# Handover from the attention loop to the MLP phase: placement of the first batches' norm statistics, transposes, scale-shift and up-projection on the vector and tensor engines

A Trainium2 kernel in raw Bass, reviewed for correctness before it was run.

## The reference

~~~python
import numpy as np
import jax
import jax.numpy as jnp
def _softmax(x, axis=-1):
    return jax.nn.softmax(x, axis=axis)
def _gelu(x):
    return jax.nn.gelu(x, approximate=True)
def _silu(x):
    return jax.nn.silu(x)
def _sigmoid(x):
    return jax.nn.sigmoid(x)
def _layernorm(x, axis=-1, eps=1e-05):
    m = jnp.mean(x, axis=axis, keepdims=True)
    v = jnp.var(x, axis=axis, keepdims=True)
    return (x - m) / jnp.sqrt(v + eps)
def _scatter_add(tgt, idx, src, axis=0):
    return tgt.at[idx].add(src)
def _segment_sum(src, seg, n):
    return jax.ops.segment_sum(src, seg, n)
kernel_name = 'mk_lm_tower_d1_tok_ids512_r4_5c5a82'
def setup_inputs(seed: int=0):
    np.random.seed(seed)
    _w = jnp.asarray
    def _rec_inputs():
        import jax
        import jax.numpy as jnp
        _rk = jax.random.key(seed)
        x = jax.random.randint(jax.random.fold_in(_rk, 1), (16, 512), 0, 12564, jnp.int32)
        return x
    x = _rec_inputs()
    def _L0_tok_setup():
        import jax, jax.numpy as jnp
        import numpy as np
        VOCAB = 50257
        PROJ_DIM = 128
        B, S = (8, 1024)
        key = jax.random.key(seed)
        kx, kw = jax.random.split(key)
        x = jax.random.randint(kx, (B, S), 0, VOCAB)
        W = jax.random.normal(kw, (PROJ_DIM, VOCAB), dtype=jnp.float32) * 0.02
        return {'x': x, 'W': W}
    _L0_tok_all = _L0_tok_setup()
    _L0_tok_in = {k: v for k, v in _L0_tok_all.items() if k in ('W',)}
    del _L0_tok_all
    def _L0_attn_setup():
        import jax, jax.numpy as jnp
        import numpy as np
        SQRT_DK = np.sqrt(512.0).astype(np.float32)
        key = jax.random.key(seed)
        k1, k2, k3 = jax.random.split(key, 3)
        x = jax.random.normal(k1, (16, 512, 128), dtype=jnp.float32)
        W1 = jax.random.normal(k2, (128, 10), dtype=jnp.float32) * 0.05
        W2 = jax.random.normal(k3, (10, 128), dtype=jnp.float32) * 0.05
        return {'x': x, 'W1': W1, 'W2': W2}
    _L0_attn_all = _L0_attn_setup()
    _L0_attn_in = {k: v for k, v in _L0_attn_all.items() if k in ('W1', 'W2')}
    del _L0_attn_all
    def _L0_ffn_setup():
        import jax, jax.numpy as jnp
        import numpy as np
        D = 128
        H = 8
        K = 4
        HD = D // H
        def _ln(x, w, b, eps=1e-05):
            m = x.mean(-1, keepdims=True)
            v = ((x - m) ** 2).mean(-1, keepdims=True)
            return (x - m) / jnp.sqrt(v + eps) * w + b
        def _spatial_experts(xn, idx, in_w, in_b, out_w, out_b):
            W = in_w[idx]
            qkv = jnp.einsum('btd,bed->bte', xn, W) + in_b[idx][:, None, :]
            q, k, v = jnp.split(qkv, 3, axis=-1)
            B, T, _ = xn.shape
            q = q.reshape(B, T, H, HD) * HD ** (-0.5)
            k = k.reshape(B, T, H, HD)
            v = v.reshape(B, T, H, HD)
            att = jax.nn.softmax(jnp.einsum('bthd,bshd->bhts', q, k), axis=-1)
            o = jnp.einsum('bhts,bshd->bthd', att, v).reshape(B, T, D)
            return jnp.einsum('btd,bod->bto', o, out_w[idx]) + out_b[idx][:, None, :]
        def _temporal_experts(xt, idx, qw, qb, kw, kb, vw, vb, pw, pb):
            B, T, _ = xt.shape
            q = (jnp.einsum('btd,bod->bto', xt, qw[idx]) + qb[idx][:, None, :]).reshape(B, T, H, HD)
            k = (jnp.einsum('btd,bod->bto', xt, kw[idx]) + kb[idx][:, None, :]).reshape(B, T, H, HD)
            v = (jnp.einsum('btd,bod->bto', xt, vw[idx]) + vb[idx][:, None, :]).reshape(B, T, H, HD)
            logits = jnp.einsum('bthd,bshd->bhts', q, k) * HD ** (-0.5)
            causal = jnp.tril(jnp.ones((T, T), dtype=bool))
            logits = jnp.where(causal, logits, -jnp.inf)
            att = jax.nn.softmax(logits, axis=-1)
            o = jnp.einsum('bhts,bshd->bthd', att, v).reshape(B, T, D)
            o = jnp.einsum('btd,bod->bto', o, pw[idx]) + pb[idx][:, None, :]
            return xt + o
        def _cross_mha(q_in, kv_in, in_w, in_b, out_w, out_b):
            B, T, _ = q_in.shape
            S = kv_in.shape[1]
            Wq, Wk, Wv = (in_w[:D], in_w[D:2 * D], in_w[2 * D:])
            bq, bk, bv = (in_b[:D], in_b[D:2 * D], in_b[2 * D:])
            q = (q_in @ Wq.T + bq).reshape(B, T, H, HD) * HD ** (-0.5)
            k = (kv_in @ Wk.T + bk).reshape(B, S, H, HD)
            v = (kv_in @ Wv.T + bv).reshape(B, S, H, HD)
            att = jax.nn.softmax(jnp.einsum('bthd,bshd->bhts', q, k), axis=-1)
            o = jnp.einsum('bhts,bshd->bthd', att, v).reshape(B, T, D)
            return o @ out_w.T + out_b
        key = jax.random.key(seed)
        ks = iter(jax.random.split(key, 40))
        B, T = (64, 64)
        p = lambda *shape: jax.random.normal(next(ks), shape, dtype=jnp.float32) * 0.02
        inp = {'x': jax.random.normal(next(ks), (B, T, D), dtype=jnp.float32), 'router_w1': p(128, D), 'router_b1': jnp.zeros((128,), jnp.float32), 'router_w2': p(2 * K, 128), 'router_b2': jnp.zeros((2 * K,), jnp.float32), 'norm_s_w': jnp.ones((D,), jnp.float32), 'norm_s_b': jnp.zeros((D,), jnp.float32), 'norm_t_w': jnp.ones((D,), jnp.float32), 'norm_t_b': jnp.zeros((D,), jnp.float32), 'sp_in_w': p(K, 3 * D, D), 'sp_in_b': jnp.zeros((K, 3 * D), jnp.float32), 'sp_out_w': p(K, D, D), 'sp_out_b': jnp.zeros((K, D), jnp.float32), 'tq_w': p(K, D, D), 'tq_b': jnp.zeros((K, D), jnp.float32), 'tk_w': p(K, D, D), 'tk_b': jnp.zeros((K, D), jnp.float32), 'tv_w': p(K, D, D), 'tv_b': jnp.zeros((K, D), jnp.float32), 'tp_w': p(K, D, D), 'tp_b': jnp.zeros((K, D), jnp.float32), 'cross_in_w': p(3 * D, D), 'cross_in_b': jnp.zeros((3 * D,), jnp.float32), 'cross_out_w': p(D, D), 'cross_out_b': jnp.zeros((D,), jnp.float32), 'norm_mlp_w': jnp.ones((D,), jnp.float32), 'norm_mlp_b': jnp.zeros((D,), jnp.float32), 'mlp_w1': p(4 * D, D), 'mlp_b1': jnp.zeros((4 * D,), jnp.float32), 'mlp_w2': p(D, 4 * D), 'mlp_b2': jnp.zeros((D,), jnp.float32)}
        return inp
    _L0_ffn_all = _L0_ffn_setup()
    _L0_ffn_in = {k: v for k, v in _L0_ffn_all.items() if k in ('router_w1', 'router_b1', 'router_w2', 'router_b2', 'norm_s_w', 'norm_s_b', 'norm_t_w', 'norm_t_b', 'sp_in_w', 'sp_in_b', 'sp_out_w', 'sp_out_b', 'tq_w', 'tq_b', 'tk_w', 'tk_b', 'tv_w', 'tv_b', 'tp_w', 'tp_b', 'cross_in_w', 'cross_in_b', 'cross_out_w', 'cross_out_b', 'norm_mlp_w', 'norm_mlp_b', 'mlp_w1', 'mlp_b1', 'mlp_w2', 'mlp_b2')}
    del _L0_ffn_all
    return {'x': x, 'L0_tok_W': _L0_tok_in['W'], 'L0_attn_W1': _L0_attn_in['W1'], 'L0_attn_W2': _L0_attn_in['W2'], 'L0_ffn_router_w1': _L0_ffn_in['router_w1'], 'L0_ffn_router_b1': _L0_ffn_in['router_b1'], 'L0_ffn_router_w2': _L0_ffn_in['router_w2'], 'L0_ffn_router_b2': _L0_ffn_in['router_b2'], 'L0_ffn_norm_s_w': _L0_ffn_in['norm_s_w'], 'L0_ffn_norm_s_b': _L0_ffn_in['norm_s_b'], 'L0_ffn_norm_t_w': _L0_ffn_in['norm_t_w'], 'L0_ffn_norm_t_b': _L0_ffn_in['norm_t_b'], 'L0_ffn_sp_in_w': _L0_ffn_in['sp_in_w'], 'L0_ffn_sp_in_b': _L0_ffn_in['sp_in_b'], 'L0_ffn_sp_out_w': _L0_ffn_in['sp_out_w'], 'L0_ffn_sp_out_b': _L0_ffn_in['sp_out_b'], 'L0_ffn_tq_w': _L0_ffn_in['tq_w'], 'L0_ffn_tq_b': _L0_ffn_in['tq_b'], 'L0_ffn_tk_w': _L0_ffn_in['tk_w'], 'L0_ffn_tk_b': _L0_ffn_in['tk_b'], 'L0_ffn_tv_w': _L0_ffn_in['tv_w'], 'L0_ffn_tv_b': _L0_ffn_in['tv_b'], 'L0_ffn_tp_w': _L0_ffn_in['tp_w'], 'L0_ffn_tp_b': _L0_ffn_in['tp_b'], 'L0_ffn_cross_in_w': _L0_ffn_in['cross_in_w'], 'L0_ffn_cross_in_b': _L0_ffn_in['cross_in_b'], 'L0_ffn_cross_out_w': _L0_ffn_in['cross_out_w'], 'L0_ffn_cross_out_b': _L0_ffn_in['cross_out_b'], 'L0_ffn_norm_mlp_w': _L0_ffn_in['norm_mlp_w'], 'L0_ffn_norm_mlp_b': _L0_ffn_in['norm_mlp_b'], 'L0_ffn_mlp_w1': _L0_ffn_in['mlp_w1'], 'L0_ffn_mlp_b1': _L0_ffn_in['mlp_b1'], 'L0_ffn_mlp_w2': _L0_ffn_in['mlp_w2'], 'L0_ffn_mlp_b2': _L0_ffn_in['mlp_b2']}
def reference(x, L0_tok_W, L0_attn_W1, L0_attn_W2, L0_ffn_router_w1, L0_ffn_router_b1, L0_ffn_router_w2, L0_ffn_router_b2, L0_ffn_norm_s_w, L0_ffn_norm_s_b, L0_ffn_norm_t_w, L0_ffn_norm_t_b, L0_ffn_sp_in_w, L0_ffn_sp_in_b, L0_ffn_sp_out_w, L0_ffn_sp_out_b, L0_ffn_tq_w, L0_ffn_tq_b, L0_ffn_tk_w, L0_ffn_tk_b, L0_ffn_tv_w, L0_ffn_tv_b, L0_ffn_tp_w, L0_ffn_tp_b, L0_ffn_cross_in_w, L0_ffn_cross_in_b, L0_ffn_cross_out_w, L0_ffn_cross_out_b, L0_ffn_norm_mlp_w, L0_ffn_norm_mlp_b, L0_ffn_mlp_w1, L0_ffn_mlp_b1, L0_ffn_mlp_w2, L0_ffn_mlp_b2):
    import jax
    import jax.numpy as jnp
    def _L0_tok_ref(x, W):
        import jax, jax.numpy as jnp
        import numpy as np
        VOCAB = 50257
        PROJ_DIM = 128
        B, S = (8, 1024)
        return jnp.take(W.T, x, axis=0)
    def _L0_attn_ref(x, W1, W2):
        import jax, jax.numpy as jnp
        import numpy as np
        SQRT_DK = np.sqrt(512.0).astype(np.float32)
        B, A, D = x.shape
        left = jnp.einsum('bad,dr->bar', x, W1)
        right = jnp.einsum('rd,bcd->brc', W2, x)
        scores = jnp.einsum('bar,brc->bac', left, right)
        attn = jax.nn.softmax(scores / SQRT_DK, axis=-1)
        out = jnp.einsum('bac,bcd->bad', attn, x)
        return out
    def _L0_ffn_ref(x, router_w1, router_b1, router_w2, router_b2, norm_s_w, norm_s_b, norm_t_w, norm_t_b, sp_in_w, sp_in_b, sp_out_w, sp_out_b, tq_w, tq_b, tk_w, tk_b, tv_w, tv_b, tp_w, tp_b, cross_in_w, cross_in_b, cross_out_w, cross_out_b, norm_mlp_w, norm_mlp_b, mlp_w1, mlp_b1, mlp_w2, mlp_b2):
        import jax, jax.numpy as jnp
        import numpy as np
        D = 128
        H = 8
        K = 4
        HD = D // H
        def _ln(x, w, b, eps=1e-05):
            m = x.mean(-1, keepdims=True)
            v = ((x - m) ** 2).mean(-1, keepdims=True)
            return (x - m) / jnp.sqrt(v + eps) * w + b
        def _spatial_experts(xn, idx, in_w, in_b, out_w, out_b):
            W = in_w[idx]
            qkv = jnp.einsum('btd,bed->bte', xn, W) + in_b[idx][:, None, :]
            q, k, v = jnp.split(qkv, 3, axis=-1)
            B, T, _ = xn.shape
            q = q.reshape(B, T, H, HD) * HD ** (-0.5)
            k = k.reshape(B, T, H, HD)
            v = v.reshape(B, T, H, HD)
            att = jax.nn.softmax(jnp.einsum('bthd,bshd->bhts', q, k), axis=-1)
            o = jnp.einsum('bhts,bshd->bthd', att, v).reshape(B, T, D)
            return jnp.einsum('btd,bod->bto', o, out_w[idx]) + out_b[idx][:, None, :]
        def _temporal_experts(xt, idx, qw, qb, kw, kb, vw, vb, pw, pb):
            B, T, _ = xt.shape
            q = (jnp.einsum('btd,bod->bto', xt, qw[idx]) + qb[idx][:, None, :]).reshape(B, T, H, HD)
            k = (jnp.einsum('btd,bod->bto', xt, kw[idx]) + kb[idx][:, None, :]).reshape(B, T, H, HD)
            v = (jnp.einsum('btd,bod->bto', xt, vw[idx]) + vb[idx][:, None, :]).reshape(B, T, H, HD)
            logits = jnp.einsum('bthd,bshd->bhts', q, k) * HD ** (-0.5)
            causal = jnp.tril(jnp.ones((T, T), dtype=bool))
            logits = jnp.where(causal, logits, -jnp.inf)
            att = jax.nn.softmax(logits, axis=-1)
            o = jnp.einsum('bhts,bshd->bthd', att, v).reshape(B, T, D)
            o = jnp.einsum('btd,bod->bto', o, pw[idx]) + pb[idx][:, None, :]
            return xt + o
        def _cross_mha(q_in, kv_in, in_w, in_b, out_w, out_b):
            B, T, _ = q_in.shape
            S = kv_in.shape[1]
            Wq, Wk, Wv = (in_w[:D], in_w[D:2 * D], in_w[2 * D:])
            bq, bk, bv = (in_b[:D], in_b[D:2 * D], in_b[2 * D:])
            q = (q_in @ Wq.T + bq).reshape(B, T, H, HD) * HD ** (-0.5)
            k = (kv_in @ Wk.T + bk).reshape(B, S, H, HD)
            v = (kv_in @ Wv.T + bv).reshape(B, S, H, HD)
            att = jax.nn.softmax(jnp.einsum('bthd,bshd->bhts', q, k), axis=-1)
            o = jnp.einsum('bhts,bshd->bthd', att, v).reshape(B, T, D)
            return o @ out_w.T + out_b
        pooled = x.mean(axis=1)
        h = jax.nn.gelu(pooled @ router_w1.T + router_b1, approximate=False)
        route = jax.nn.softmax(h @ router_w2.T + router_b2, axis=-1)
        idx_s = jnp.argmax(route[:, :K], axis=-1)
        idx_t = jnp.argmax(route[:, K:], axis=-1)
        xn = _ln(x, norm_s_w, norm_s_b)
        spatial_out = _spatial_experts(xn, idx_s, sp_in_w, sp_in_b, sp_out_w, sp_out_b)
        xt = _ln(x, norm_t_w, norm_t_b)
        temporal_out = _temporal_experts(xt, idx_t, tq_w, tq_b, tk_w, tk_b, tv_w, tv_b, tp_w, tp_b)
        fused = _cross_mha(spatial_out, temporal_out, cross_in_w, cross_in_b, cross_out_w, cross_out_b)
        x = x + fused
        h2 = _ln(x, norm_mlp_w, norm_mlp_b)
        x = x + (jax.nn.gelu(h2 @ mlp_w1.T + mlp_b1, approximate=False) @ mlp_w2.T + mlp_b2)
        return x
    h = _L0_tok_ref(x, L0_tok_W)
    h = h + _L0_attn_ref(_layernorm(h, axis=-1), L0_attn_W1, L0_attn_W2)
    h = h + _L0_ffn_ref(_layernorm(h, axis=-1), L0_ffn_router_w1, L0_ffn_router_b1, L0_ffn_router_w2, L0_ffn_router_b2, L0_ffn_norm_s_w, L0_ffn_norm_s_b, L0_ffn_norm_t_w, L0_ffn_norm_t_b, L0_ffn_sp_in_w, L0_ffn_sp_in_b, L0_ffn_sp_out_w, L0_ffn_sp_out_b, L0_ffn_tq_w, L0_ffn_tq_b, L0_ffn_tk_w, L0_ffn_tk_b, L0_ffn_tv_w, L0_ffn_tv_b, L0_ffn_tp_w, L0_ffn_tp_b, L0_ffn_cross_in_w, L0_ffn_cross_in_b, L0_ffn_cross_out_w, L0_ffn_cross_out_b, L0_ffn_norm_mlp_w, L0_ffn_norm_mlp_b, L0_ffn_mlp_w1, L0_ffn_mlp_b1, L0_ffn_mlp_w2, L0_ffn_mlp_b2)
    return h
_drawn_inputs = setup_inputs
def setup_inputs(seed=0):
    import zlib
    import numpy as np
    out = dict(_drawn_inputs(seed))
    spreads = {'L0_ffn_router_b1': (0.0, 0.8),
     'L0_ffn_router_b2': (0.0, 2.0),
     'L0_ffn_norm_s_w': (1.0, 0.6),
     'L0_ffn_norm_s_b': (0.0, 2.0),
     'L0_ffn_norm_t_w': (1.0, 0.6),
     'L0_ffn_norm_t_b': (0.0, 0.8),
     'L0_ffn_sp_in_b': (0.0, 2.0),
     'L0_ffn_sp_out_b': (0.0, 2.0),
     'L0_ffn_tq_b': (0.0, 2.0),
     'L0_ffn_tk_b': (0.0, 2.0),
     'L0_ffn_tv_b': (0.0, 0.8),
     'L0_ffn_tp_b': (0.0, 0.8),
     'L0_ffn_cross_in_b': (0.0, 0.408),
     'L0_ffn_cross_out_b': (0.0, 0.1),
     'L0_ffn_norm_mlp_w': (1.0, 0.6),
     'L0_ffn_norm_mlp_b': (0.0, 0.8),
     'L0_ffn_mlp_b1': (0.0, 0.302),
     'L0_ffn_mlp_b2': (0.0, 0.1)}
    factors = {'L0_ffn_router_w1': 8.0,
     'L0_ffn_router_w2': 8.0,
     'L0_ffn_sp_in_w': 64.0,
     'L0_ffn_sp_out_w': 64.0,
     'L0_ffn_tq_w': 8.0,
     'L0_ffn_tk_w': 8.0,
     'L0_ffn_tv_w': 8.0,
     'L0_ffn_tp_w': 8.0}
    for name, (base, spread) in spreads.items():
        noise = np.random.default_rng([zlib.crc32(name.encode()), seed]).standard_normal(out[name].shape)
        drawn = base * np.exp(spread * noise) if base else spread * noise
        out[name] = jnp.asarray(drawn.astype(out[name].dtype))
    for name, factor in factors.items():
        out[name] = (out[name] * factor).astype(out[name].dtype)
    return out
~~~

## The kernel before

This version passed the check below.

Parts that the change does not touch are left out, as marked.

~~~python
from contextlib import ExitStack
import concourse.bass as bass
from concourse import mybir
ALU = mybir.AluOpType
ACT = mybir.ActivationFunctionType
AX_X = mybir.AxisListType.X
F32 = mybir.dt.float32
BF16 = mybir.dt.bfloat16
I32 = mybir.dt.int32
U32 = mybir.dt.uint32
P = 128
B, T = 16, 512
NB = T // P
H, HD = 8, 16
K = 4
F = 4 * P
NPART = 3
Q_PARTS = (0, 0, 0, 1, 1, 2)
K_PARTS = (0, 1, 2, 0, 1, 0)
NPROD = len(Q_PARTS)
NEG_STEPS = 4
RA = NPROD * HD
RB = RA + NPART
D1 = 10
KEYS_AT = P // 2
RA1 = P // 2
RB1 = RA1 + NPART
GQ = H // 4
EPS = 1e-5
SCALE = HD ** -0.5
SCALE_D = 512.0 ** -0.5
NEG = -1e30
EXP_AND_LN = 6
GELU_SET = 10
TURN_AT, KEEP_MAXIMA_AT = (19, 6), (18, 5)
PROJECT_AT = (3, 9, 12)
KEPT_AT = (4, 10)
WEIGH_AFTER = 9
VALUES_AT = 16
GROUP_1_AT, GROUP_2_AT = (30, 31), (14, 15)
SWAP_AT, RECIP_AT = 21, 24
OUTPUT_AT, KEEP_AT = 29, 31
PROJECT_PARTS, OUTPUT_PARTS = (1, 1, 4), 2
LAG = 8
TILES = H * NB
EARLY_AT, EARLY_TILES = 27, 10
DVE_LOOP_AT = 2, 8
HALF = TILES // 2
RL, RC, RP = 3, 3, 3
W_Q, W_K, W_V, W_BQ, W_BK, W_BV = 0, P, 2 * P, 3 * P, 3 * P + 1, 3 * P + 2
IN_COLS = W_BV + P
O_W, O_B = 0, P
OUT_COLS = P + 1
DESK = (("qT", "mC", "kT", "vT", "hS", "oT"), ("qC", "mS", "kC", "vC", "hT", "oC"), ("qS", "mT", "kS", "vS", "hC"))
DESK_BATCH = {"qT": 0, "mC": -2, "kT": 0, "vT": 0, "hS": 0, "oT": -1, "qC": -1, "mS": 0, "kC": -1, "vC": -1, "hT": 0,
              "oC": -2, "qS": 1, "mT": 0, "kS": 1, "vS": 1, "hC": -1}
STEADY = (2, B - 1)
LAST = B + 2
# ... lines 59 to 65 left out
DESK_FIRST = desk_count(STEADY[0])
DESK_USES = sum(len(s) for s in DESK)
# ... lines 68 to 98 left out
def program(nc, x_ids, table, w12, router_w1, router_b1, router_w2, router_b2, norms, s_in, s_out, t_in, t_out,
            c_in, c_out, c_bias, mlp_w1, mlp_b1, mlp_w2, mlp_b2, out):
    out_v = out.rearrange("b (n p) d -> b p n d", p=P)
    with ExitStack() as ctx:
        ident = ctx.enter_context(nc.sbuf_tensor("ident", [P, P], F32))
        low = ctx.enter_context(nc.sbuf_tensor("low", [P, 1], F32))
        high = ctx.enter_context(nc.sbuf_tensor("high", [P, 1], F32))
        eps_t = ctx.enter_context(nc.sbuf_tensor("eps_t", [P, NB], F32))
        minus_half = ctx.enter_context(nc.sbuf_tensor("minus_half", [P, NB], F32))
        norm_cols = ctx.enter_context(nc.sbuf_tensor("norm_cols", [P, 6], F32))
        expert = ctx.enter_context(nc.sbuf_tensor("expert", [1, 2 * B], I32))
        X = ctx.enter_context(nc.sbuf_tensor("X", [P, B * NB, P + 2], F32))
        xhatT = ctx.enter_context(nc.sbuf_tensor("xhatT", [P, B, T], F32))
        psum = ctx.enter_context(nc.psum_tensor("psum", [P, 8, 512], F32))
        scrap = ctx.enter_context(nc.sbuf_tensor("scrap", [1, 1], F32))
# ... lines 114 to 133 left out
def embed_and_mix(nc, shared, x_ids, table, w12, router_w1, router_b1, router_w2, router_b2, norms, out_v):
    scrap, ident, low, high, eps_t, minus_half, norm_cols, expert, X, xhatT, psum = shared
    with ExitStack() as ctx:
        def sb(name, shape, dt=F32):
            return ctx.enter_context(nc.sbuf_tensor(name, shape, dt))
        def sem(name):
            return ctx.enter_context(nc.semaphore(name))
# ... lines 141 to 218 left out
        MAXIMA, LR, TURN, POOLED = 4, (5, 7), 6, 7
        LOADS = 6
        HALF_AT = B
        TURN_LAG, PART_LAG, SCORE_LAG = 1, 2, 3
        LATER = ((30, 60), (74, 94), (104, 114)), ((50, 60), (84, 94))
        with nc.Block() as block:
# ... lines 225 to 288 left out
            def _(dve):
                def statistics(source, b, six_ready, stats, mv):
                    for n in range(NB):
                        last = nc.vector.bn_stats(six[:, n, :], source(n))
# ... lines 293 to 330 left out
                def first_norm(b, odd):
                    if isinstance(b, int) and b == HALF_AT + 1:
                        negate(0)
                    if exists(b):
                        dve.wait_ge(got[odd], 64 * pair_of(b, odd) + 64)
                        settle(nc, scrap)
                        statistics(lambda n: tokens(h, b, n), b, six1, stats1, mv)
                    for k in range(2):
                        if exists(b - SCORE_LAG):
# ... lines 340 to 359 left out
                def second_norms(b, odd):
                    if exists(b):
# ... lines 362 to 372 left out
                        settle(nc, scrap)
                        statistics(lambda n: tokens(h, b, n), b, six2, stats2, mv2[:, odd, :, :])
                    if isinstance(b, int) and b == B + 1:
                        dve.wait_ge(pooled_in, B)
# ... lines 377 to 382 left out
                    if exists(b - 1):
# ... lines 384 to 390 left out
                        settle(nc, scrap)
                        statistics(lambda n: xs[:, 1 - odd, n, :], b - 1, six3, stats3, mv3)
                dve.wait_ge(x_kept[0], 8 * B)
                dve.wait_ge(x_kept[1], 8 * B)
# ... lines 395 to 492 left out
            def _(pe):
# ... lines 494 to 561 left out
                def pool_tokens(b, odd):
# ... lines 563 to 566 left out
                    last.then_inc(pooled_in, 1)
                def turn(b, odd):
                    pe.wait_ge(xh_ready, b + 1)
                    at_least(pe, xhatT_kept, b)
# ... lines 571 to 573 left out
                def mix_and_turn(b, odd):
# ... lines 575 to 584 left out
                    if exists(b - 3):
                        turn(b - 3, 1 - odd)
                def route():
                    pe.wait_ge(r_dve, 1)
# ... lines 589 to 598 left out
def attend_and_feed_forward(nc, shared, s_in, s_out, t_in, t_out, c_in, c_out, c_bias, mlp_w1, mlp_b1, mlp_w2, mlp_b2,
                            out_v):
    scrap, ident, low, high, eps_t, minus_half, norm_cols, expert, X, xhatT, psum = shared
    with ExitStack() as ctx:
        def sb(name, shape, dt=F32):
            return ctx.enter_context(nc.sbuf_tensor(name, shape, dt))
        def sem(name):
            return ctx.enter_context(nc.semaphore(name))
        KINDS = "STC"
# ... lines 608 to 691 left out
        TURN, DOWN = (0, 6), (5, 7)
        FIRST_UP = (B + 1, 1)
        LOGITS, SUMS, DESK_BANK = RL, RL + RC, RL + RC + 1
# ... lines 695 to 760 left out
        with nc.Block() as block:
# ... lines 762 to 839 left out
            def _(pool):
# ... lines 841 to 915 left out
                def slot_program(i, slot):
                    (kn, bn), (ka, ba), (kb, bb), (ko, bo) = units(i, slot)
                    if isinstance(i, int) and (i, slot) == FIRST_UP:
                        feed(0, 0)
                        feed(1, 1)
# ... lines 921 to 974 left out
                nc.gpsimd.affine_select(out=causal[:, T - P:T], in_=causal[:, T - P:T], compare_op=ALU.is_ge, fill=NEG,
                                        base=0, pattern=[[-1, P]], channel_multiplier=1).then_inc(masks_made, 1)
                affine(xt, 0, 1, "xt")
                pool.wait_ge(w_fixed, 48)
                whole_loop(pool, slot_program)
                halves_of_pairs(pool, feed, 2, B // 2, B // 2 + 2, 1)
            @block.vector
            def _(dve):
                for k in KINDS:
                    last = nc.vector.memset(ks[k][RA:P, :, :], 1.0)
                last.then_inc(consts, 1)
                def statistics(b):
                    for n in range(NB):
                        last = nc.vector.bn_stats(six[:, n, :], tokens(X, b, n))
                    last.then_inc(six_r, 1)
                    dve.wait_ge(six_r, b + 1)
                    settle(nc, scrap)
                    for n in range(NB):
                        last = nc.vector.bn_aggr(mv[:, n, :], six[:, n, :])
                    last.then_inc(stats, 1)
                def normalise(b, odd):
                    dve.wait_ge(stats, b + 1)
                    dve.wait_ge(root, b + 1)
                    at_least(dve, turned, b - 1)
                    for n in range(NB):
                        last = nc.vector.tensor_scalar(xs[odd][:, n, :], tokens(X, b, n), mv[:, n, 0:1], rstd[:, n:n + 1],
                                                       ALU.subtract, ALU.mult)
                    last.then_inc(normed, 1)
                def finish(b, odd):
                    dve.wait_ge(down_done, b + 1)
                    dve.wait_ge(base_b, b + 1)
                    at_least(dve, stored[odd], 16 * pair_of(b, odd))
                    nc.vector.tensor_tensor(y[odd], base, psum[:, DOWN[odd], :]
                                            .rearrange("p (n d) -> p n d", n=NB), ALU.add).then_inc(y_ready, 1)
                def scale_shift(b, odd):
                    dve.wait_ge(turned, b + 1)
                    at_least(dve, up_done, F // P * (b - 1))
                    nc.vector.tensor_scalar(hT[odd], psum[:, TURN[odd], :], norm_cols[:, 4:5], norm_cols[:, 5:6],
                                            ALU.mult, ALU.add).then_inc(hT_ready, 1)
                def stages(b, odd):
                    if exists(b):
                        normalise(b, odd)
                    if exists(b - 1):
                        scale_shift(b - 1, 1 - odd)
                    if exists(b + 1):
                        statistics(b + 1)
                    if exists(b - 3):
                        finish(b - 3, 1 - odd)
                def reduce(kind, b, n):
                    u = unit_no(kind, b)
                    dve.wait_ge(scored, TILES * u + n + 1)
                    tile = psum[:, ring_place(kind, b, n, RL), :]
                    if kind == "T":
                        dve.sem_inc(scored_seen, 1)
                        last_key = P * (n % NB + 1)
                        nc.vector.tensor_tensor_reduce(tile[:, 0:last_key], tile[:, 0:last_key],
                                                       causal[:, T - last_key:T], 1.0, NEG, ALU.add, ALU.max,
                                                       mx[kind][:, n:n + 1]).then_inc(reduced, 1)
                    else:
                        nc.vector.tensor_reduce(mx[kind][:, n:n + 1], tile, AX_X, ALU.max, negate=True).then_inc(reduced, 1)
                def keep_maxima(kind, b, half):
                    if not exists(b):
                        return
                    u = unit_no(kind, b)
                    use = desk_use("hm"[half] + kind, b)
                    dve.wait_ge(desk_full, use + 1)
                    at_least(dve, neg_step[half], NEG_STEPS * u)
                    nc.vector.tensor_scalar(ng[:, half, :], desk[0:HALF, 0:P], -1.0 if kind == "T" else 1.0, None, ALU.mult)\
                        .then_inc(desk_free, 1)
                def values(kind, b):
                    if not exists(b):
                        return
                    dve.wait_ge(desk_full, desk_use("v" + kind, b) + 1)
                    if not isinstance(b, int) or b >= 1:
                        dve.wait_ge(summed, 8 * (unit_no(kind, b - 1) + 1))
                    for g in range(GQ):
                        last = nc.vector.tensor_tensor(
                            va[kind][:, :, g, :, HD * g:HD * g + HD],
                            desk.rearrange("p (n g j d) -> p n g j d", n=NB, g=GQ, j=4)[:, :, g],
                            w_in[kind][:, W_BV + 64 * g:W_BV + 64 * g + 64].rearrange("p (j d) -> p j d", j=4)
                            .unsqueeze(1).broadcast_to([P, NB, 4, HD]), ALU.add)
                        if g == 0:
                            last.then_inc(v_ready[kind], 1)
                        else:
                            last.then_inc(desk_free, 1)
                def swap(kind, b):
                    u = unit_no(kind, b)
                    dve.wait_ge(s_merged, u + 1)
                    at_least(dve, recip, u)
                    settle(nc, scrap)
                    nc.vector.stream_shuffle(s_right[:], s_all[:], mask=list(range(HD, 32)) + list(range(HD)))\
                        .then_inc(swapped, 1)
                def slot_program(i, slot, first, end):
                    (kn, bn), (ka, ba), (kb, bb), (ko, bo) = units(i, slot)
                    for n in range(first, end):
                        if isinstance(i, int) and (i, slot) == FIRST_UP and n == 0:
                            statistics(0)
                            stages(0, 0)
                            normalise(1, 1)
                            scale_shift(0, 0)
                        if exists(ba):
                            reduce(ka, ba, n)
                        if n == KEEP_MAXIMA_AT[0]:
                            keep_maxima(ka, ba, 0)
                        if n == KEEP_MAXIMA_AT[1]:
                            keep_maxima(kb, bb, 1)
                        if n == VALUES_AT:
                            values(kn, bn)
                        if exists(bo):
                            if n == SWAP_AT:
                                swap(ko, bo)
                            if n == KEEP_AT and ko == "T":
                                at = desk_use("oT", bo)
                                dve.wait_ge(desk_full, at + 1)
                                dve.wait_ge(affine_done, input_no("xres", bo) + 1)
                                if not isinstance(bo, int) or bo >= 1:
                                    dve.wait_ge(desk_full, desk_use("vC", bo - 1) + 1)
                                nc.vector.scalar_tensor_tensor(out=t_outT[:], in0=desk, scalar=w_out["T"][:, O_B:O_B + 1],
                                                               in1=xres[:], op0=ALU.add, op1=ALU.add)\
                                    .then_inc(desk_free, 1)
                            if n == KEEP_AT and ko == "C":
                                dve.wait_ge(desk_full, desk_use("oC", bo) + 1)
                                dve.wait_ge(x_biased, bo + 1)
                                xb = X[:, bass.ds(NB * bo, NB), 0:P]
                                nc.vector.tensor_tensor(xb, xb, desk.rearrange("p (n d) -> p n d", n=NB), ALU.add)\
                                    .then_inc(desk_free, 1)
                dve.wait_ge(ones_in, 1)
                values("S", 0)
                dve.wait_ge(folded, 1)
                nc.vector.tensor_copy(folds[:, :, 0:P], psum[:, LOGITS, :].rearrange("p (k n) -> p k n", k=K))\
                    .then_inc(fold_kept, 1)
                dve.wait_ge(w_fixed, 48)
                nc.vector.tensor_scalar(folds[:, :, P], psum[:, LOGITS + 1, 0:K], w_in["C"][:, W_BQ:W_BQ + 1], None, ALU.add)\
                    .then_inc(fold_kept, 1)
                dve.wait_ge(masks_made, 1)
                whole_loop_from(dve, slot_program, *DVE_LOOP_AT)
                statistics(2)
                halves_of_pairs(dve, stages, 2, B // 2 - 1, B // 2 + 2, 1)
            @block.scalar
            def _(act):
                def project(kind, b, c):
                    if not exists(b):
                        return
                    n = 2 * unit_no(kind, b) + c
                    act.wait_ge(desk_full, desk_use("qk"[c] + kind, b) + 1)
                    at_least(act, rem_done, n - 1)
                    shift = w_fold[:, P:P + 1] if kind == "C" and c == 0 else w_in[kind][:, W_BQ + c:W_BQ + c + 1]
                    nc.scalar.activation(f32[c][:], desk, ACT.Identity, bias=shift)\
                        .then_inc(desk_free, 1)
                def exponential(kind, b, n):
                    u = unit_no(kind, b)
                    t0 = first_key(kind, n)
                    act.wait_ge(logits_in, TILES * u + n + 1)
                    if n % 4 == 0:
                        at_least(act, summed, 8 * u + n // 4 - RP + 1)
                    nc.scalar.activation(probs[:, group_place(kind, b, n // 4), n % 4, t0:T], psum[:, LOGITS + ring_place(kind, b, n, RC), t0:T], ACT.Exp,
                                         scale=SCALE).then_inc(exped, 1)
                def second_group(kind, b, step):
                    u = unit_no(kind, b)
                    if step == 0:
                        act.wait_ge(summed, 8 * u + 8)
                        at_least(act, u_merged, u)
                        nc.scalar.activation(s_high[:], sums, ACT.Ln, bias=high[:], scale=low[:])
                    else:
                        nc.scalar.activation(u_high[:], sums, ACT.Copy, scale=high[:]).then_inc(high_out, 1)
                def first_group(kind, b, step):
                    u = unit_no(kind, b)
                    if step == 0:
                        act.wait_ge(summed, 8 * u + 4)
                        at_least(act, swapped, u)
                        nc.scalar.activation(s_all[:], sums, ACT.Ln, bias=low[:], scale=high[:])
                    else:
                        at_least(act, o_ready, u)
                        nc.scalar.activation(u_all[:], sums, ACT.Copy, scale=low[:]).then_inc(low_out, 1)
                def reciprocal(kind, b):
                    u = unit_no(kind, b)
                    act.wait_ge(swapped, u + 1)
                    at_least(act, o_ready, u)
                    nc.scalar.activation(s_recip[:], s_right[:], ACT.Exp, scale=-1.0).then_inc(recip, 1)
                def slot_program(i, slot):
                    (kn, bn), (ka, ba), (kb, bb), (ko, bo) = units(i, slot)
                    for n in range(TILES):
                        if n in GROUP_2_AT and exists(bo):
                            second_group(ko, bo, GROUP_2_AT.index(n))
                        if n == RECIP_AT and exists(bo):
                            reciprocal(ko, bo)
                        for c in range(2):
                            if n == KEPT_AT[c]:
                                project(kn, bn, c)
                        if n in GROUP_1_AT and exists(bb):
                            first_group(kb, bb, GROUP_1_AT.index(n))
                        if n < LAG and exists(bo):
                            exponential(ko, bo, TILES - LAG + n)
                        if n >= LAG and exists(bb) and not issued_early(kb, bb, n - LAG):
                            exponential(kb, bb, n - LAG)
                        for m in early_tiles(i, slot, n):
                            exponential(ka, ba, m)
                nc.scalar.add_instruction(mybir.InstLoadActFuncSet(
                    name=nc.get_next_instruction_name(), engine=mybir.EngineType.Activation, ins=[], outs=[],
                    act_func_set_id=EXP_AND_LN))
                project("S", 0, 0)
                project("S", 0, 1)
                whole_loop(act, slot_program)
                nc.scalar.add_instruction(mybir.InstLoadActFuncSet(
                    name=nc.get_next_instruction_name(), engine=mybir.EngineType.Activation, ins=[], outs=[],
                    act_func_set_id=GELU_SET))
                act.wait_ge(loaded, 64)
                def gelu(b, odd):
                    at_least(act, down_done, b - 1)
                    for f in range(F // P):
                        act.wait_ge(up_done, F // P * b + f + 1)
                        nc.scalar.activation(gT[odd][:, f, :], psum[:, 1 + f, :], ACT.Gelu, bias=b1[:, f:f + 1])\
                            .then_inc(gelu_done, 1)
                halves_of_pairs(act, gelu, 1, B // 2, B // 2)
            @block.tensor
            def _(pe):
                def turn(b, odd):
                    pe.wait_ge(normed, b + 1)
                    at_least(pe, hT_ready, b - 1)
                    for n in range(NB):
                        last = nc.tensor.transpose(psum[:, TURN[odd], P * n:P * n + P], xs[odd][:, n, :], ident[:])
                    last.then_inc(turned, 1)
                def up(b, odd):
                    if isinstance(b, int) and b == 0:
                        pe.wait_ge(loaded, 64)
                    pe.wait_ge(hT_ready, b + 1)
                    for f in range(F // P):
                        at_least(pe, gelu_done, F // P * (b - 1) + f + 1)
                        nc.tensor.matmul(psum[:, 1 + f, :], w1[:, P * f:P * f + P], hT[odd], start=True, stop=True)\
                            .then_inc(up_done, 1)
                def down(b, odd):
                    pe.wait_ge(gelu_done, F // P * b + F // P)
                    at_least(pe, y_ready, b - 1)
                    for n in range(NB):
                        for f in range(F // P):
                            last = nc.tensor.matmul(psum[:, DOWN[odd], P * n:P * n + P], gT[odd][:, f, P * n:P * n + P],
                                                    w2[:, f, :], start=(f == 0), stop=(f == F // P - 1))
                    last.then_inc(down_done, 1)
                def stages(b, odd):
                    if exists(b):
                        turn(b, odd)
                    if exists(b - 1):
                        up(b - 1, 1 - odd)
                    if exists(b - 2):
                        down(b - 2, odd)
# ... lines 1220 to 1233 left out
                        elif c == 0:
                            pe.wait_ge(win_in[kind], 16 * b + 16)
                            pe.wait_ge(affine_done, input_no({"S": "xn", "T": "xt"}[kind], b) + 1)
                    width = T // PROJECT_PARTS[c]
                    at = slice(width * part, width * part + width)
                    if c < 2:
                        last = nc.tensor.matmul(desk[:, at], weight[:, P * c:P * c + P], source[:, at],
                                                start=True, stop=True)
                    else:
                        for n in range(width // P * part, width // P * (part + 1)):
                            last = nc.tensor.matmul(desk[:, P * n:P * n + P], source[:, P * n:P * n + P],
                                                    w_in[kind][:, W_V:W_V + P], start=True, stop=True)
                    if part == PROJECT_PARTS[c] - 1:
                        last.then_inc(desk_full, 1)
                def score(kind, b, n):
                    u = unit_no(kind, b)
                    if n == 0:
                        pe.wait_ge(stack_in[kind], 16 * 2 * NPROD * (b + 1))
                    at_least(pe, reduced, TILES * u + n - RL + 1)
                    hd, tb = n // NB, n % NB
                    keys = P * (tb + 1) if kind == "T" else T
                    nc.tensor.matmul(psum[:, ring_place(kind, b, n, RL), 0:keys], qs[kind][0:RA, hd, P * tb:P * tb + P],
                                     ks[kind][0:RA, hd, 0:keys], start=True, stop=True).then_inc(scored, 1)
                def turn_maxima(kind, b, half):
                    if not exists(b):
                        return
                    pe.wait_ge(reduced, TILES * unit_no(kind, b) + HALF * (half + 1))
                    at_least(pe, desk_free, desk_use("hm"[half] + kind, b))
                    nc.tensor.transpose(desk[0:HALF, 0:P], mx[kind][:, HALF * half:HALF * half + HALF], ident[:])\
                        .then_inc(desk_full, 1)
                def logits(kind, b, n):
                    u = unit_no(kind, b)
                    if n % HALF == 0:
                        pe.wait_ge(rows_in[n // HALF][kind], 16 * NPART * (b + 1))
                    at_least(pe, exped, TILES * u + n - RC + 1)
                    hd, s, t0 = n // 16 * 4 + n % 4, n // 4 % NB, first_key(kind, n)
                    bank = LOGITS + ring_place(kind, b, n, RC)
                    nc.tensor.matmul(psum[:, bank, t0:T], ks[kind][0:RB, hd, P * s:P * s + P],
                                     qs[kind][0:RB, hd, t0:T], start=True, stop=True).then_inc(logits_in, 1)
                def weigh(kind, b, q):
                    u = unit_no(kind, b)
                    g, s = q // NB, q % NB
                    if kind == "T":
                        pe.wait_ge(cut, 2 * NB * b + q + 1)
                    else:
                        pe.wait_ge(exped, TILES * u + 4 * q + 4)
                    if q == 0:
                        pe.wait_ge(v_ready[kind], b + 1)
                        pe.wait_ge(desk_free, desk_use("v" + kind, b) + 1)
                        at_least(pe, high_out, u)
                    if q == NB:
                        pe.wait_ge(low_out, u + 1)
                    t0 = first_key(kind, 4 * q)
                    for j in range(4):
                        last = nc.tensor.matmul(sums[32 * j:32 * j + 32, t0:T], va[kind][:, s, g, j, :],
                                                probs[:, group_place(kind, b, q), j, t0:T], start=(s == 0),
                                                stop=(kind == "T" or s == NB - 1), skip_group_check=(kind == "T"))
                    last.then_inc(summed, 1)
                def output(kind, b, part):
                    u = unit_no(kind, b)
                    if part == 0:
                        pe.wait_ge(o_ready, u + 1)
                        pe.wait_ge(desk_free, desk_use("o" + kind, b))
                        if kind != "C":
                            pe.wait_ge(wout_in, 16 * b + 16)
                    width = T // OUTPUT_PARTS
                    at = slice(width * part, width * part + width)
                    if kind == "C":
                        for n in range(width // P * part, width // P * (part + 1)):
                            last = nc.tensor.matmul(desk[:, P * n:P * n + P], oT[:, P * n:P * n + P],
                                                    w_out[kind][:, O_W:O_W + P], start=True, stop=True)
                    else:
                        last = nc.tensor.matmul(desk[:, at], w_out[kind][:, O_W:O_W + P], oT[:, at],
                                                start=True, stop=True)
                    if part == OUTPUT_PARTS - 1:
                        last.then_inc(desk_full, 1)
                def slot_program(i, slot):
                    (kn, bn), (ka, ba), (kb, bb), (ko, bo) = units(i, slot)
                    for n in range(TILES):
                        if n == TURN_AT[0]:
                            turn_maxima(ka, ba, 0)
                        if n == TURN_AT[1]:
                            turn_maxima(kb, bb, 1)
                        for c in range(3):
                            if 0 <= n - PROJECT_AT[c] < PROJECT_PARTS[c]:
                                project(kn, bn, c, n - PROJECT_AT[c])
                        if n < LAG and exists(bo):
                            logits(ko, bo, TILES - LAG + n)
                        if n >= LAG and exists(bb) and not issued_early(kb, bb, n - LAG):
                            logits(kb, bb, n - LAG)
                        for m in early_tiles(i, slot, n):
                            logits(ka, ba, m)
                        q, rest = divmod(n - LAG - WEIGH_AFTER, 4)
                        if rest == 0 and q < 0 and exists(bo):
                            weigh(ko, bo, q + 8)
                        if rest == 0 and q >= 0 and exists(bb):
                            weigh(kb, bb, q)
                        if exists(ba):
                            score(ka, ba, n)
                        if isinstance(i, int) and (i, slot) == FIRST_UP and n == OUTPUT_AT:
                            turn(0, 0)
                            up(0, 0)
                        if 0 <= n - OUTPUT_AT < OUTPUT_PARTS and exists(bo) and ko != "S":
                            output(ko, bo, n - OUTPUT_AT)
                for c in range(3):
                    for part in range(PROJECT_PARTS[c]):
                        project("S", 0, c, part)
                pe.wait_ge(ones_in, 1)
                pe.wait_ge(consts, 1)
                pe.wait_ge(w_fixed, 48)
                pe.wait_ge(s_outs_in, 16)
                for e in range(K):
                    nc.tensor.matmul(psum[:, LOGITS, P * e:P * e + P], s_outs[:, e, 0:P], w_in["C"][:, W_Q:W_Q + P],
                                     start=True, stop=True)
                for e in range(K):
                    last = nc.tensor.matmul(psum[:, LOGITS + 1, e:e + 1], w_in["C"][:, W_Q:W_Q + P], s_outs[:, e, P:P + 1],
                                            start=True, stop=True)
                last.then_inc(folded, 1)
                pe.wait_ge(fold_kept, 2)
                whole_loop(pe, slot_program)
                turn(1, 1)
                pe.wait_ge(desk_free, desk_use("oC", B - 1) + 1)
                halves_of_pairs(pe, stages, 2, B // 2, B // 2 + 1, 1)
def kernel(**inputs):
    import numpy as np
    from concourse import bacc
    from concourse.bass_utils import run_bass_kernel_spmd
    a = {k.removeprefix("L0_").removeprefix("ffn_"): np.asarray(v) for k, v in inputs.items()}
    rows = np.arange(P).reshape(GQ, 4, HD).transpose(1, 0, 2).reshape(P)
    mixed = np.arange(P).reshape(H, HD).T.reshape(P)
    def columns(*parts):
        return np.concatenate([p if p.ndim == 2 else p[:, None] for p in parts], axis=1)
    def spread(row):
        return np.broadcast_to(row, (P, P))
    def pack_in(wq, wk, wv, bq, bk, bv):
        return columns(wq[mixed].T, wk[mixed].T, wv.T, bq[mixed], bk[mixed], spread(bv))
    def thirds(w):
        return w[0:P], w[P:2 * P], w[2 * P:3 * P]
    w12 = np.zeros((P, P), np.float32)
    for g in range(NPROD):
        w12[:, D1 * g:D1 * g + D1] = a["attn_W1"]
        w12[:, KEYS_AT + D1 * g:KEYS_AT + D1 * g + D1] = a["attn_W2"].T
    given = {
        "x_ids": np.asarray(a["x"]).reshape(B * NB, P).T,
        "table": a["tok_W"].T,
        "w12": w12,
        "router_w1": a["router_w1"].T,
        "router_b1": a["router_b1"][:, None],
        "router_w2": a["router_w2"].T,
        "router_b2": np.broadcast_to(a["router_b2"], (B, 2 * K)),
        "norms": columns(a["norm_s_w"], a["norm_s_b"], a["norm_t_w"], a["norm_t_b"], a["norm_mlp_w"], a["norm_mlp_b"]),
        "s_in": np.stack([pack_in(*thirds(a["sp_in_w"][k]), *thirds(a["sp_in_b"][k])) for k in range(K)]),
        "s_out": np.stack([columns(a["sp_out_w"][k][:, rows], a["sp_out_b"][k]) for k in range(K)]),
        "t_in": np.stack([pack_in(a["tq_w"][k], a["tk_w"][k], a["tv_w"][k], a["tq_b"][k], a["tk_b"][k], a["tv_b"][k])
                          for k in range(K)]),
        "t_out": np.stack([columns(a["tp_w"][k].T[rows], a["tp_b"][k]) for k in range(K)]),
        "c_in": pack_in(*thirds(a["cross_in_w"]), *thirds(a["cross_in_b"])),
        "c_out": columns(a["cross_out_w"].T[rows], a["cross_out_b"]),
        "c_bias": spread(a["cross_out_b"]),
        "mlp_w1": a["mlp_w1"].T,
        "mlp_b1": a["mlp_b1"].reshape(F // P, P).T,
        "mlp_w2": a["mlp_w2"].T.reshape(F // P, P, P).transpose(1, 0, 2),
        "mlp_b2": spread(a["mlp_b2"]),
    }
    nc = bacc.Bacc("TRN2", target_bir_lowering=False, num_devices=1)
    arrays, args = {}, []
    for name, value in given.items():
        arrays[f"in_{name}"] = np.ascontiguousarray(value)
        args.append(nc.dram_tensor(f"in_{name}", value.shape, mybir.dt.from_np(value.dtype), kind="ExternalInput").ap())
    args.append(nc.dram_tensor("out_0", (B, T, P), F32, kind="ExternalOutput").ap())
    program(nc, *args)
    r = run_bass_kernel_spmd(nc, [arrays], core_ids=[0])
    return r.results[0]["out_0"]
~~~

## The change

The change takes the first MLP batch's transpose, scale-shift and up-projection out of the final attention slot, so that the vector engine no longer stalls there until the tensor engine reaches tile 29. In their place the vector engine computes batch 2's statistics, whose inputs are long finished. The tensor engine starts the MLP pipeline after its loop with `stages(0, 0)` and `stages(1, 1)`, and the vector engine answers with `scale_shift(0, 0)` after its own loop.

~~~diff
--- before.py
+++ after.py
@@ -1070,9 +1070,9 @@
                         if isinstance(i, int) and (i, slot) == FIRST_UP and n == 0:
                             statistics(0)
                             stages(0, 0)
                             normalise(1, 1)
-                            scale_shift(0, 0)
+                            statistics(2)
                         if exists(ba):
                             reduce(ka, ba, n)
                         if n == KEEP_MAXIMA_AT[0]:
                             keep_maxima(ka, ba, 0)
@@ -1107,9 +1107,9 @@
                 nc.vector.tensor_scalar(folds[:, :, P], psum[:, LOGITS + 1, 0:K], w_in["C"][:, W_BQ:W_BQ + 1], None, ALU.add)\
                     .then_inc(fold_kept, 1)
                 dve.wait_ge(masks_made, 1)
                 whole_loop_from(dve, slot_program, *DVE_LOOP_AT)
-                statistics(2)
+                scale_shift(0, 0)
                 halves_of_pairs(dve, stages, 2, B // 2 - 1, B // 2 + 2, 1)
             @block.scalar
             def _(act):
                 def project(kind, b, c):
@@ -1329,11 +1329,8 @@
                         if rest == 0 and q >= 0 and exists(bb):
                             weigh(kb, bb, q)
                         if exists(ba):
                             score(ka, ba, n)
-                        if isinstance(i, int) and (i, slot) == FIRST_UP and n == OUTPUT_AT:
-                            turn(0, 0)
-                            up(0, 0)
                         if 0 <= n - OUTPUT_AT < OUTPUT_PARTS and exists(bo) and ko != "S":
                             output(ko, bo, n - OUTPUT_AT)
                 for c in range(3):
                     for part in range(PROJECT_PARTS[c]):
@@ -1350,9 +1347,10 @@
                                             start=True, stop=True)
                 last.then_inc(folded, 1)
                 pe.wait_ge(fold_kept, 2)
                 whole_loop(pe, slot_program)
-                turn(1, 1)
+                stages(0, 0)
+                stages(1, 1)
                 pe.wait_ge(desk_free, desk_use("oC", B - 1) + 1)
                 halves_of_pairs(pe, stages, 2, B // 2, B // 2 + 1, 1)
 def kernel(**inputs):
     import numpy as np
~~~

## The check

The check is the build for the chip, then a run in the instruction-level simulator with its race detector on. The run must end, and the outputs must be finite and agree with the reference within bounds. The ways it can end:

A. it passes
B. a data race: two accesses to the same memory (SBUF, PSUM or DRAM) that nothing orders, a PSUM bank conflict among them
C. a semaphore race: a wait that different increments can meet, or an increment or clear that is not ordered with a wait and can change what the wait sees
D. deadlock or hang: instructions wait on each other for ever, whether the build finds the cycle, the simulator stops, or the run times out
E. NaN or inf turns up in an output or on the way
F. wrong values: finite, but they differ from the reference by more than the check allows
G. a read of memory that was never written or still holds another tile's data, or an access out of bounds
H. the build refuses the kernel: no space, an operand or instruction that the hardware rules do not allow, or a check of the builder such as low-precision accumulation
I. the chip stops the program with an error

## The review, before the run

**Which units are live at the changed place.** `FIRST_UP` is trip 17, slot 1. From `DESK_BATCH`, the only unit still existing there is the output unit C of batch 15. In slot 2 of that trip no unit exists. The code that moved past the loop therefore moves past the tail of C 15 only.

**Order and counts.**
- Vector engine before: statistics 0, normalise 0, statistics 1, normalise 1, scale_shift 0, rest of slot, statistics 2, then `stages` from 2.
- Vector engine after: the same calls with statistics 2 and scale_shift 0 exchanged. `six_r`, `stats`, `normed` and `hT_ready` still rise one batch at a time.
- Tensor engine after: `stages(0, 0)` emits only turn 0. `stages(1, 1)` emits turn 1 and `up(0, 0)`; its `down(-1)` does not exist. The later `stages(2, …)` gives turn 2, up 1, down 0. No batch is skipped or doubled, and the parities match `1 - odd`.

**Deadlock.**
- The vector engine's `statistics(2)` waits only on its own `six_r`. It then does swap and keep for C 15 without needing `turned`.
- The tensor engine finishes `output("C", 15)`, then turn 0 (`normed` ≥ 1) and turn 1 (`normed` ≥ 2). Both were signalled at the start of the slot.
- `up(0, 0)` waits for `hT_ready` ≥ 1. The vector engine reaches `scale_shift(0, 0)` after its keep, which needs `desk_full` from the output already issued and `x_biased`. `scale_shift` then needs `turned` ≥ 1, already signalled.
- The `desk_free` wait follows and is met by the same keep. There is no cycle. The old order, where the vector engine blocked on tile 29 before swap, was tighter.

**`six`, `mv`, `rstd` (single buffers).**
- `statistics(2)` overwrites `mv` after `normalise(1, 1)`, which waited for `root` ≥ 2. The producer of `rstd` has therefore finished with the old `mv`.
- Normalise directly followed by statistics already occurs in `stages(0, 0)`, because `scale_shift(-1)` does not exist. The new adjacency is not a new pattern.
- The feed of batch 2 can now see `stats` = 3 earlier. That increment still follows normalise 1 in vector-engine order, as in steady state.

**X.** Batch 2 got its last add in trip 4 (`oC` is batch i−2). The only add still pending is batch 15, which `statistics(2)` does not read.

**PSUM.**
- Bank 0 (`TURN[0]`) was in the score ring. `turn_maxima` for C 15 waited for all 32 reductions in slot 0 of trip 17.
- Banks 1 and 2 are covered by the same wait.
- Banks 3 and 4 were logits. `weigh` at q = 7 waits for `exped` up to tile 32 of C 15, at n = 13.
- Bank 6 (`TURN[1]`) is the sums bank. Turn 1 still comes after `output`'s `pe.wait_ge(o_ready, u + 1)`, as before.
- Bank 7 is not touched before `desk_use("oC", B - 1) + 1`.
- Turn 2 rewrites bank 0 only after `at_least(pe, hT_ready, b - 1)`, that is ≥ 1.

**SBUF of the MLP phase.** `xs[0]` and `xs[1]` are written at the same point as before. `hT[0]` is written later than before, still behind `turned` ≥ 1. If any of these share storage with attention buffers, the new times are no earlier. `xs[0]` is reused by normalise 2, which waits `turned` ≥ 1.

**Lost indirect ordering.** The waits taken out of the slot were vector on `turned`, before its first tile, and tensor on `normed`, `loaded` and `hT_ready`, at tile 29. Swap, keep and output carry their own waits (`s_merged`, `recip`, `desk_full`, `x_biased`, `o_ready`, `desk_free`). The same code runs in earlier trips without those extra waits.

**Numerics, shapes, build.** The same instructions run with the same operands. `stages` and `scale_shift` are defined before use, and `up(0, 0)` still waits `loaded` ≥ 64.

**Least trust.** The early `stats` increment deserves it, because the body of `feed`, which rewrites `rstd`, is not shown. The existing 0-to-1 step and the steady state impose the same requirement on it.

A 0.93, B 0.025, C 0.01, D 0.015, E 0.003, F 0.007, G 0.004, H 0.004, I 0.002

Forecast: A

## The result

The version failed with a data race.

~~~text
RaceCondition: Single-core race (core 0)
WRITE(scrap) without proper synchronization with prior op WRITE(scrap) which is DVE instruction #3152, but this WRITE is only synchronized with DVE instructions through #3151.
Prior Instruction I-7056 : DVE Memset wait:S[six_r]>=3 out=[dt.float32@scrap_set:[[1, 1], [1, 1]]] mode=Const constant=0 
Current Instruction I-7063 : DVE Memset wait:S[recip2]>=47 out=[dt.float32@scrap_set:[[1, 1], [1, 1]]] mode=Const constant=0 
~~~

## The repair

A later version passed the same check. Against the failing version:

~~~diff
--- before.py
+++ after.py
@@ -38,19 +38,19 @@
 WEIGH_AFTER = 9
 VALUES_AT = 16
 GROUP_1_AT, GROUP_2_AT = (30, 31), (14, 15)
 SWAP_AT, RECIP_AT = 21, 24
 OUTPUT_AT, KEEP_AT = 29, 31
 PROJECT_PARTS, OUTPUT_PARTS = (1, 1, 4), 2
 LAG = 8
 TILES = H * NB
 EARLY_AT, EARLY_TILES = 27, 10
-DVE_LOOP_AT = 2, 8
+DVE_LOOP_AT = 2, 5
 HALF = TILES // 2
 RL, RC, RP = 3, 3, 3
 W_Q, W_K, W_V, W_BQ, W_BK, W_BV = 0, P, 2 * P, 3 * P, 3 * P + 1, 3 * P + 2
 IN_COLS = W_BV + P
 O_W, O_B = 0, P
 OUT_COLS = P + 1
 DESK = (("qT", "mC", "kT", "vT", "hS", "oT"), ("qC", "mS", "kC", "vC", "hT", "oC"), ("qS", "mT", "kS", "vS", "hC"))
 DESK_BATCH = {"qT": 0, "mC": -2, "kT": 0, "vT": 0, "hS": 0, "oT": -1, "qC": -1, "mS": 0, "kC": -1, "vC": -1, "hT": 0,
               "oC": -2, "qS": 1, "mT": 0, "kS": 1, "vS": 1, "hC": -1}
@@ -1065,19 +1065,18 @@
                     nc.vector.stream_shuffle(s_right[:], s_all[:], mask=list(range(HD, 32)) + list(range(HD)))\
                         .then_inc(swapped, 1)
                 def slot_program(i, slot, first, end):
                     (kn, bn), (ka, ba), (kb, bb), (ko, bo) = units(i, slot)
                     for n in range(first, end):
                         if isinstance(i, int) and (i, slot) == FIRST_UP and n == 0:
                             statistics(0)
                             stages(0, 0)
                             normalise(1, 1)
-                            statistics(2)
                         if exists(ba):
                             reduce(ka, ba, n)
                         if n == KEEP_MAXIMA_AT[0]:
                             keep_maxima(ka, ba, 0)
                         if n == KEEP_MAXIMA_AT[1]:
                             keep_maxima(kb, bb, 1)
                         if n == VALUES_AT:
                             values(kn, bn)
                         if exists(bo):
@@ -1103,18 +1102,19 @@
                 dve.wait_ge(folded, 1)
                 nc.vector.tensor_copy(folds[:, :, 0:P], psum[:, LOGITS, :].rearrange("p (k n) -> p k n", k=K))\
                     .then_inc(fold_kept, 1)
                 dve.wait_ge(w_fixed, 48)
                 nc.vector.tensor_scalar(folds[:, :, P], psum[:, LOGITS + 1, 0:K], w_in["C"][:, W_BQ:W_BQ + 1], None, ALU.add)\
                     .then_inc(fold_kept, 1)
                 dve.wait_ge(masks_made, 1)
                 whole_loop_from(dve, slot_program, *DVE_LOOP_AT)
                 scale_shift(0, 0)
+                statistics(2)
                 halves_of_pairs(dve, stages, 2, B // 2 - 1, B // 2 + 2, 1)
             @block.scalar
             def _(act):
                 def project(kind, b, c):
                     if not exists(b):
                         return
                     n = 2 * unit_no(kind, b) + c
                     act.wait_ge(desk_full, desk_use("qk"[c] + kind, b) + 1)
                     at_least(act, rem_done, n - 1)
~~~

## Which parts matter

Each of these was run through the same check:

- only the part of the repair at lines 47 to 47 (from `DVE_LOOP_AT = 2, 8`) of the failing version: failed with a data race, as before
- only the part of the repair at lines 1074 to 1074 (from `statistics(2)`) of the failing version: deadlocked ("DeadlockException: Deadlock detected! / simulate(): machine quiescent with 13 timeline(s) still parked — deadlock: /   core 0 I-14060: parked on SemWait { wait: SyncWait { sync_type: semaphore, id: 213, ant_name: Some("normed_r"), wait_mode: sem_ge_imm, wait_value: Some(3), wait_reg: None }, receive_overhead_ns: 12 }")
- only the part of the repair at lines 1112 to 1112 (from `halves_of_pairs(dve, stages, 2, B // 2 - 1, B // 2 + 2, 1)`) of the failing version: failed with a data race, as before
- the repair without its part at lines 47 to 47 (from `DVE_LOOP_AT = 2, 8`) of the failing version: passed the check
- the repair without its part at lines 1074 to 1074 (from `statistics(2)`) of the failing version: failed with a data race, as before
- the repair without its part at lines 1112 to 1112 (from `halves_of_pairs(dve, stages, 2, B // 2 - 1, B // 2 + 2, 1)`) of the failing version: deadlocked ("DeadlockException: Deadlock detected! / simulate(): machine quiescent with 13 timeline(s) still parked — deadlock: /   core 0 I-14064: parked on SemWait { wait: SyncWait { sync_type: semaphore, id: 213, ant_name: Some("normed_r"), wait_mode: sem_ge_imm, wait_value: Some(3), wait_reg: None }, receive_overhead_ns: 12 }")

## Why

**The fault.** The change puts `statistics(2)` into the `FIRST_UP` slot, directly after `normalise(1, 1)`. Inside `statistics` the code runs `dve.wait_ge(six_r, b + 1)`, then `settle(nc, scrap)`, then four `bn_aggr`, the last with `.then_inc(stats, 1)`. The tool message shows that `settle` is a memset of 0 into the [1, 1] tile `scrap`.

Later in the same slot, at `n == SWAP_AT` (tile 21), `swap(ko, bo)` runs another `settle(nc, scrap)`. `FIRST_UP` is trip 17, slot 1. `DESK_BATCH["oC"]` is -2, so the output unit there is C of batch 15. Its waits are `dve.wait_ge(s_merged, u + 1)` and `at_least(dve, recip, u)`.

Both instructions are recognisable in the message. The prior memset carries `S[six_r]>=3`, which is b + 1 for b = 2. The current one carries `S[recip2]>=47`, which fits u = 47, the last of 3 × 16 units.

**Why nothing orders them.** The checker does not accept vector program order. For these two writes it wants a wait that leads back to an increment made by the first write or by a vector compute instruction after it, or an explicit drain between them.
- The `six_r` wait proves the vector engine's work only up to the last `bn_stats`, which stands just before the memset. That fits "synchronized with DVE instructions through #3151", with the memset as #3152.
- The next proof is `stats` = 3. On the vector engine only `normalise(2, …)` waits for it, and that comes after the loop.
- The waits of `swap` evidently do not pass on that proof, since the tool reports the vector engine as synchronised only through #3151.

In the passing version every `statistics(b)` was followed by `normalise(b, …)` with `dve.wait_ge(stats, b + 1)` before the next `settle`. Before the swap, `normalise(1, 1)` had waited for `stats` ≥ 2, which covers the memset of `statistics(1)`.

**The repair.** The two lines that matter are one move: `statistics(2)` leaves the slot and returns behind the loop, after `scale_shift(0, 0)`.
- The memset of `swap` now comes first. The memset of `statistics(2)` waits for `six_r` ≥ 3, which the last `bn_stats` of batch 2 raises, and that `bn_stats` now stands after the swap. The tool counts vector instructions as synchronised "through" a number, so this wait covers the memset of `swap` as well.
- The following `settle`, in `statistics(3)`, comes after the `stats` ≥ 3 wait of `normalise(2, …)`.

This is a real ordering, not a silenced check.

**What the part runs decide.**
- Without the `DVE_LOOP_AT` line the repair passed, and that line alone still raced. It has nothing to do with the fault.
- Without the removal, the race stayed. The added line alone also raced, because the copy in the slot remained.
- With the removal but without the added line, the kernel deadlocked, because no `statistics(2)` is left. In code order on the vector engine, `normalise(2, …)` stands first in `stages` and waits for `stats` ≥ 3; the next statistics call, for batch 3, stands behind it. On the tensor engine, `turn(2, …)` waits for `normed` ≥ 3. So the tensor engine waits for the vector engine, which waits for a value that nothing produces. The printed line, `normed_r` at 3, fits the tensor engine's wait.

The other moved code, `scale_shift(0, 0)` after the loop and the tensor engine's `stages(0, 0)` and `stages(1, 1)`, stays in the repair and passed. It is not at fault.

**Not settled.** A `dve.wait_ge(stats, 3)` before the swap should also order the two memsets (not run). No run shows whether a separate scrap tile for `swap` would do (not run).

## On a chip

Probably only the checker objects. By the tool message both writes put the constant 0 into the same [1, 1] tile from the same engine, so either order leaves the same bytes, and no printed line reads `scrap`. This rests on the message and the printed code; no run on a chip is shown, and the body of `settle` is left out.

## The review in hindsight

The step that fell short is under "Lost indirect ordering": "Swap, keep and output carry their own waits … The same code runs in earlier trips without those extra waits." Of the removed waits this is right: they did not order the two memsets. But it looked only at what was removed, and took it that a swap in this slot otherwise meets the same surroundings as in earlier trips. In earlier trips no `statistics` call, still unwaited, stands in front of it.

The review also checked only one of the new adjacencies. "The new adjacency is not a new pattern" was about normalise followed by statistics. The pair that raced was another new one, statistics followed by swap.

`scrap` is missing from the list of buffers, although `settle(nc, scrap)` is printed in both functions. Asking of each call which later vector wait proves it finished gives `stats` ≥ 3 for `statistics(2)`. The only vector wait on `stats` in this block is in `normalise`, and `normalise(2, …)` runs after the swap. The waits of `swap` are on `s_merged` and `recip`. The explicit `dve.wait_ge(six_r, b + 1)` between two vector instructions already showed that this kernel does not lean on same-engine order.

"Least trust" pointed at the early `stats` increment, close to the place, but asked about `rstd` and `feed` rather than about who on the vector engine waits for it.

The deadlock analysis, the PSUM banks and the order of the moved transposes held as far as the runs show: the repaired version keeps the tensor engine's moves and the late `scale_shift(0, 0)`, and passes.

## What to carry to other kernels

When a block of work moves on one engine, list every tile that it writes, scratch and dummy targets included, and find the next read or write of each in the new order. For each pair, two matmuls or transposes of the tensor engine on the same row tile apart, name the wait or explicit drain that proves the first write finished. Program order on the vector engine did not satisfy the race detector here, and a wait on the instruction just before a write does not cover the write itself. A helper that was always followed by a wait on its closing semaphore loses that cover when it is placed in front of code that does not wait for it.
